# A change to a kernel

A Trainium2 kernel in raw Bass. Each change is traced through the code before it is run; then its result is given, and at the end why.

## The inputs

From the reference program:

~~~python
kernel_name = 'mk_adj_resnorm_d4_adj_r2_9e31ba'
~~~

The reference program's inputs, by name, type and shape:

~~~text
x: float32 [4096, 64]
adj: float32 [4096, 4096]
L0_gnn_W: float32 [64, 64]
L0_gnn_b: float32 [64]
L1_gnn_W: float32 [64, 64]
L1_gnn_att_self: float32 [8, 8]
L1_gnn_att_neigh: float32 [8, 8]
L1_gnn_bias: float32 [8, 8]
L2_gnn_weight: float32 [4, 64, 64]
~~~

## The kernel

This version passes the check below. Parts that the changes do not touch are left out, as marked.

~~~python
from contextlib import ExitStack
import concourse.bass as bass
from concourse import mybir
P = 128
F32, BF16 = mybir.dt.float32, mybir.dt.bfloat16
FP8, U8, I32 = mybir.dt.float8e4, mybir.dt.uint8, mybir.dt.int32
ALU = mybir.AluOpType
ACT = mybir.ActivationFunctionType
AX_X = mybir.AxisListType.X
RMAX = bass.bass_isa.ReduceOp.max
ONE_FP8 = 56.0
STEP = float(2.0 ** 60)
# ... lines 13 to 19 left out
class Chain:
    def __init__(self, eng, sem, passed=None):
        self.passed = passed
        self.eng, self.sem, self.n, self.loop = eng, sem, 0, 0
# ... lines 24 to 26 left out
    def wait(self):
        self.eng.wait_ge(self.sem, self.loop + self.n)
        if self.passed is not None:
            self.eng.sem_inc(self.passed, 1)
    def do(self, ins):
        self(ins)
        self.wait()
    def body(self, i, per):
        self.start, self.per, self.loop = self.n, per, i * per
    def end(self, count):
        assert self.n - self.start == self.per, (self.n - self.start, self.per)
        self.n, self.loop = self.start + self.per * count, 0
def graph_layers(nc, x, adj, w0, b0, w1, att_self, att_neigh, bias1, w2, out, sc_rows, sc_x):
    N, F = x.shape
    H, D = att_self.shape
    K = w2.shape[0]
    T = N // P
    TP = T // 2
    PAIRS = H // 2
    C = 2 * (D + 1)
    C3 = 3 * C
# ... lines 48 to 54 stand in the diff
    adj_t = adj.rearrange("(t p) n -> t p n", p=P)
    with ExitStack() as ctx:
        def sb(name, shape, dt=F32):
            return ctx.enter_context(nc.sbuf_tensor(name, shape, dt))
        def sem(name):
            return ctx.enter_context(nc.semaphore(name))
        adj8 = sb("adj8", [P, T, N], U8)
        big = sb("big", [P, 3 * N])
        feat = sb("feat", [P, T, F])
        aux = sb("aux", [P, 2 * T * C3], F32)
        r_h = sb("r_h", [P, 2, T, C])
        s_d = sb("s_d", [P, T, 2, D + 1])
        den = sb("den", [P, T, H])
        fac = sb("fac", [P, 4, T, H])
        n_cols = sb("n_cols", [P, 2, H, T])
        cols = sb("cols", [P, 2, 2 * T])
        n_cur, k_cur = cols[:, 0, :], cols[:, 1, :]
        g_val = sb("g_val", [P, T, 2, C])
        mask_4 = sb("mask_4", [P, N // 4])
        ident = sb("ident", [P, P])
        b0_b = sb("b0_b", [P, F])
        b1_b = sb("b1_b", [P, F])
        deg2 = sb("deg2", [P, 2, T])
        deg = sb("deg", [P, T])
        dinv = sb("dinv", [P, T])
# ... lines 80 to 86 stand in the diff
        stage = [big[:, NH * q:NH * (q + 1)] for q in range(4)]
        row_buf = [big[:, 2 * N + N // 4 * r:2 * N + N // 4 * (r + 1)] for r in range(4)]
        zeros = row_buf[0].bitcast(BF16)[:, 0:512]
        x_tr = adj8[:, T - 4:T, :].rearrange("p a n -> p (a n)").bitcast(F32)[:, 0:TP * P]
        xw = aux[:, 0:T * F].rearrange("p (t f) -> p t f", f=F)
        z_res = aux[:, T * F:T * F + 2 * F].rearrange("p (a f) -> p a f", f=F)
        z_part = aux[:, T * F + 2 * F:T * F + 5 * F].bitcast(BF16).rearrange("p (u q f) -> p u q f", u=2, q=3)
        x1 = big[:, N:N + T * F].rearrange("p (t f) -> p t f", f=F)
        work = big[:, 0:T * F].rearrange("p (t f) -> p t f", f=F)
        x1_b = work
        x1_tr = big[:, 2 * N:2 * N + TP * P]
        s_rows = big[0:8 * H, 2 * N + TP * P:2 * N + TP * P + T // 8 * P].rearrange("p (b c) -> p b c", c=P)
        s_row = [big[:, 0:N], big[:, N:2 * N]]
        mask = [big[:, 2 * N + N // 4 * r:2 * N + N // 4 * (r + 1)] for r in range(4)] + [mask_4[:, :]]
        g = aux[:, 0:T * C3].bitcast(BF16).rearrange("p (t e q c) -> p t e q c", t=T, e=2, q=3)
        g_next = aux[:, T * C3:2 * T * C3].bitcast(BF16).rearrange("p (t e q c) -> p t e q c", t=T, e=2, q=3)
        TF = T * F
        early = r_h[:, :, :, :].rearrange("p e t c -> p (e t c)")
# ... lines 105 to 117 stand in the diff
        w_zeroed = sem("w_zeroed")
        w_issued = sem("w_issued")
        stage_loaded = [sem(f"stage{q}_loaded") for q in range(4)]
        deg_ready = sem("deg_ready")
        stage_read_act = sem("stage_read_act")
        stage_read_dve = sem("stage_read_dve")
        const_ready = sem("const_ready")
        dve_did = sem("dve_did")
        act_passed = sem("act_passed")
        pe_passed = sem("pe_passed")
        pool_passed = sem("pool_passed")
        act_did = sem("act_did")
        pool_did = sem("pool_did")
        tr_done = sem("tr_done")
        tr_copied = sem("tr_copied")
        prod_done = sem("prod_done")
        prod_copied = sem("prod_copied")
        zero_ready = sem("zero_ready")
        dinv_ready = sem("dinv_ready")
# ... lines 137 to 160 left out
        row_free = [sem("row0_free"), sem("row1_free")]
# ... lines 162 to 168 left out
        g_made = sem("g_made")
        g_loaded = sem("g_loaded")
        sums_ready = sem("sums_ready")
        sums_used = sem("sums_used")
        x1_back = sem("x1_back")
# ... lines 174 to 200 stand in the diff
        def bcast(ap2, n):
            return ap2.unsqueeze(2).to_broadcast([P, ap2.shape[1], n])
        def row_of(pr, e):
            return 16 * pr + (64 if e == 0 else 16)
        def buffer_free(pr, k):
# ... lines 206 to 209 left out
        def prepare(eng, chain, pr, dst):
            fh = feat[:, :, bass.ds(pr * 2 * D, 2 * D)].rearrange("p t (e d) -> p t e d", e=2)
            for m, o in ((1, 0), (3, D + 1)):
                fm = fac[:, m, :, bass.ds(pr * 2, 2)]
                chain(eng.tensor_tensor(g_val[:, :, :, o:o + D], fh, fm.unsqueeze(3).to_broadcast([P, T, 2, D]), ALU.mult))
                chain(eng.tensor_copy(g_val[:, :, :, o + D], fm))
            chain.wait()
            chain.do(eng.tensor_copy(dst[:, :, :, 0, :], g_val[:, :, :, :]))
            chain.do(eng.tensor_tensor(g_val[:, :, :, :], g_val[:, :, :, :], dst[:, :, :, 0, :], ALU.subtract))
            chain.do(eng.tensor_copy(dst[:, :, :, 1, :], g_val[:, :, :, :]))
            chain.do(eng.tensor_tensor(g_val[:, :, :, :], g_val[:, :, :, :], dst[:, :, :, 1, :], ALU.subtract))
            return eng.tensor_copy(dst[:, :, :, 2, :], g_val[:, :, :, :])
        def combine(eng, chain, pr):
            a = fac[:, 0, :, bass.ds(pr * 2, 2)]
            c = fac[:, 2, :, bass.ds(pr * 2, 2)]
            for e in range(2):
                mb, md = r_h[:, e, :, 0:D + 1], r_h[:, e, :, D + 1:C]
                chain(eng.tensor_tensor(md, s_d[:, :, e, :], md, ALU.subtract))
                chain(eng.tensor_tensor(mb, mb, bcast(a[:, :, e], D + 1), ALU.mult))
            chain.wait()
            for e in range(2):
                md = r_h[:, e, :, D + 1:C]
                chain(eng.tensor_tensor(md, md, bcast(c[:, :, e], D + 1), ALU.mult))
            chain.wait()
            for e in range(2):
                mb, md = r_h[:, e, :, 0:D + 1], r_h[:, e, :, D + 1:C]
                chain(eng.tensor_tensor(feat[:, :, bass.ds((pr * 2 + e) * D, D)], mb[:, :, 0:D], md[:, :, 0:D], ALU.add))
                chain(eng.tensor_tensor(den[:, :, bass.ds(pr * 2 + e, 1)], mb[:, :, D:D + 1], md[:, :, D:D + 1], ALU.add))
            chain.wait()
        def divide(eng, chain, h0, h1):
            f = feat[:, :, h0 * D:h1 * D]
            f4 = f.rearrange("p t (h d) -> p t h d", d=D)
            chain.do(eng.tensor_tensor(f4, f4, den[:, :, h0:h1].unsqueeze(3).to_broadcast([P, T, h1 - h0, D]), ALU.mult))
            return eng.tensor_tensor(f, f, b1_b[:, h0 * D:h1 * D].unsqueeze(1).to_broadcast([P, T, (h1 - h0) * D]), ALU.add)
        @block.sync
        def _(sp):
            for m in range(2):
                sp.dma_start(feat[:, HALF * m:HALF * (m + 1), :], x_t[:, HALF * m:HALF * (m + 1), :]).then_inc(x_loaded[m], 16)
            sp.wait_ge(w_issued, 1)
            for q in range(4):
                sp.dma_start(stage[q], adj_t[q // 2][:, q % 2 * NH:(q % 2 + 1) * NH]).then_inc(stage_loaded[q], 16)
            with sp.Fori(1, HALF) as i:
                for q in range(4):
                    sp.wait_ge(stage_read_act, 4 * i + q - 3)
                    sp.wait_ge(stage_read_dve, 4 * i + q - 3)
                    sp.dma_start(stage[q], adj_t[bass.ds(2 * i + q // 2, 1), :, q % 2 * NH:(q % 2 + 1) * NH].rearrange("a p n -> (a p) n"))\
                        .then_inc(stage_loaded[q], 16)
            def store_x1(b):
                sp.wait_ge(x1_ready, b + 1)
                sp.dma_start(sc_x_t[:, 8 * b:8 * b + 8, :], x1[:, 8 * b:8 * b + 8, :]).then_inc(x1_stored, 16)
            s_of_head = sc_rows.rearrange("(t h) c -> h t c", h=H)
            row_of_tiles = [row.rearrange("p (t c) -> p t c", c=P) for row in s_row]
            def store_s(b):
                sp.wait_ge(srow_copied, b + 1)
                sp.dma_start(sc_rows[8 * H * b:8 * H * (b + 1), :], s_rows[:, b, :]).then_inc(srow_stored, 16)
            def load_s(b):
                sp.dma_start(row_of_tiles[0][:, 8 * b:8 * b + 8, :], s_of_head[0:1, 8 * b:8 * b + 8, :].to_broadcast([P, 8, P]))\
# ... lines 267 to 269 left out
            sp.wait_ge(srow_stored, 16)
            sp.wait_ge(x1_ready, 2)
# ... lines 272 to 276 left out
            sp.wait_ge(srow_stored, 48)
            load_s(2)
            sp.wait_ge(x1_ready, 4)
            store_s(3)
            load_s(1)
            sp.wait_ge(srow_stored, 64)
            load_s(3)
            store_x1(3)
            sp.wait_ge(x1_stored, 64)
            sp.wait_ge(tr_done, 2 * GROUPS)
            sp.dma_start(row_of_tiles[1], s_of_head[1:2, :, :].to_broadcast([P, T, P])).then_inc(row_loaded[1], 16)
            with sp.Fori(1, PAIRS) as pr:
                for e in range(2):
                    sp.wait_ge(row_free[e], 2 * pr)
                    sp.dma_start(row_of_tiles[e], s_of_head[bass.ds(2 * pr + e, 1), :, :].to_broadcast([P, T, P])).then_inc(row_loaded[e], 16)
# ... lines 292 to 299 stand in the diff
            sp.wait_ge(out_stored, 16 * len(L3_STEPS))
        @block.gpsimd
        def _(pool):
            chain = Chain(pool, pool_did, pool_passed)
            pool.sem_inc(sums_used, 1)
            chain.do(nc.gpsimd.memset(ident[:, :], 0.0))
            nc.gpsimd.affine_select(out=ident[:, :], in_=ident[:, :], compare_op=ALU.not_equal, fill=1.0,
                                    base=0, pattern=[[-1, P]], channel_multiplier=1).then_inc(const_ready, 1)
            pool.wait_ge(prod_copied, GROUPS)
            with pool.Fori(0, HALF) as i:
                chain.body(i, 2 * 7)
                for u in range(2):
                    t = bass.ds(2 * i + u, 1)
                    pool.wait_ge(rows_free, 2 * i + u + 3)
                    pool.wait_ge(dinv_ready, 2 * i + u + 1)
                    pool.sem_inc(pool_passed, 1)
                    chain.do(nc.gpsimd.tensor_tensor(xw[:, t, :], xw[:, t, :], dinv[:, t].unsqueeze(2).to_broadcast([P, 1, F]), ALU.mult))
                    chain.do(nc.gpsimd.tensor_copy(z_part[:, u, 0:1, :], xw[:, t, :]))
                    chain.do(nc.gpsimd.tensor_tensor(z_res[:, 0:1, :], xw[:, t, :], z_part[:, u, 0:1, :], ALU.subtract))
                    chain.do(nc.gpsimd.tensor_copy(z_part[:, u, 1:2, :], z_res[:, 0:1, :]))
                    chain.do(nc.gpsimd.tensor_tensor(z_res[:, 1:2, :], z_res[:, 0:1, :], z_part[:, u, 1:2, :], ALU.subtract))
                    nc.gpsimd.tensor_copy(z_part[:, u, 2:3, :], z_res[:, 1:2, :]).then_inc(z_ready, 1)
                    chain.do(nc.gpsimd.tensor_tensor(xw[:, t, :], xw[:, t, :], dinv[:, t].unsqueeze(2).to_broadcast([P, 1, F]), ALU.mult))
                    chain.do(nc.gpsimd.tensor_tensor(xw[:, t, :], xw[:, t, :], b0_b[:, :].unsqueeze(1), ALU.add))
                chain.end(HALF)
            pool.sem_inc(zb_ready, 1)
# ... lines 326 to 328 left out
            with pool.Fori(0, PAIRS - 1) as pr:
                chain.body(pr, 8 + 10)
                pool.wait_ge(g_loaded, pr + 1)
                prepare(nc.gpsimd, chain, pr + 1, g_next).then_inc(g_made, 1)
                pool.wait_ge(sums_ready, pr + 1)
                combine(nc.gpsimd, chain, pr)
                pool.sem_inc(sums_used, 1)
                chain.end(PAIRS - 1)
            pool.wait_ge(g_loaded, PAIRS)
# ... lines 338 to 345 stand in the diff
            act.wait_ge(w_zeroed, 1)
            for e in range(2):
                rows = slice(e * F, (e + 1) * F)
                act.dma_start(w0_d[rows, e * F:(e + 1) * F], w0).then_inc(w_loaded, 16)
                act.dma_start(w1_d[rows, e, 0:F], w1).then_inc(w_loaded, 16)
            act.dma_start(b0_b[:, :], b0.rearrange("(a n) -> a n", a=1).to_broadcast([P, F])).then_inc(w_loaded, 16)
            act.dma_start(b1_b[:, :], bias1.rearrange("h d -> (h d)").rearrange("(a n) -> a n", a=1).to_broadcast([P, F])).then_inc(w_loaded, 16)
            for m, att in enumerate((att_self, att_neigh)):
                act.dma_start(g_val[:, 0:4, :, :].rearrange("p t e c -> p (t e c)")[:, m * F:(m + 1) * F],
                              att.rearrange("h d -> (h d)").rearrange("(a n) -> a n", a=1).to_broadcast([P, F])).then_inc(w_loaded, 16)
            act.sem_inc(w_issued, 1)
            chain.do(nc.scalar.activation(root[:, 0:1], epsc[:, 0:1], ACT.Sqrt))
            def copy_transposed(dst, g, n):
                act.wait_ge(tr_done, n)
                nc.scalar.activation(dst[:, 4 * g * P:4 * (g + 1) * P], bank[4 + g % 2][:, :], ACT.Copy).then_inc(tr_copied, 1)
            for grp in range(GROUPS):
                copy_transposed(x_tr, grp, grp + 1)
            act.wait_ge(prod_done, GROUPS)
            def rows8(j, u, n):
                for c in range(2):
                    act.wait_ge(stage_loaded[2 * u + c], 16 * n)
                    nc.scalar.activation(adj8[:, bass.ds(j, 1), c * NH:(c + 1) * NH].rearrange("p a n -> p (a n)"), stage[2 * u + c],
                                         ACT.Copy, scale=ONE_FP8).then_inc(stage_read_act, 1)
                act.wait_ge(deg_ready, j + 1)
                nc.scalar.activation(root[:, bass.ds(j, 1)], deg[:, bass.ds(j, 1)], ACT.Sqrt, bias=1.0, scale=1.0 / ONE_FP8).then_inc(root_ready, 1)
            with act.Fori(0, HALF) as i:
                for u in range(2):
                    rows8(2 * i + u, u, i + 1)
            def norm_root(n, t0, t1):
                act.wait_ge(var_ready, n)
                nc.scalar.activation(root[:, t0:t1], stat[:, t0:t1], ACT.Sqrt, bias=epsc[:, 0:1], scale=1.0 / F).then_inc(std_ready, 1)
            def square(src, dst, n, b):
                act.wait_ge(centred, n)
                nc.scalar.activation(dst[:, 8 * b:8 * b + 8, :], src[:, 8 * b:8 * b + 8, :], ACT.Square).then_inc(squared, 1)
            def evacuate(b):
                for t in range(8 * b, 8 * b + 8):
                    nc.scalar.activation(work[:, t, :], bank[b][:, t % 8 * F:(t % 8 + 1) * F], ACT.Copy, scale=dinv[:, t:t + 1])\
# ... lines 383 to 385 left out
            for b in range(GROUPS + 2):
# ... lines 387 to 394 left out
                if 1 <= b <= GROUPS:
                    norm_root(b, 8 * b - 8, 8 * b)
                    copy_transposed(x1_tr, b - 1, GROUPS + b)
                if 2 <= b:
                    act.wait_ge(srow_done, b - 1)
                    nc.scalar.activation(s_rows[:, b - 2, :], bank[b - 2][0:8 * H, 0:P], ACT.Copy).then_inc(srow_copied, 1)
# ... lines 401 to 406 left out
            with act.Fori(0, PAIRS) as pr:
                chain.body(pr, 1)
                chain.do(nc.scalar.activation(k_cur, n_cols[:, 1, bass.ds(2 * pr, 2), :].rearrange("p h t -> p (h t)"), ACT.Copy))
                chain.end(PAIRS)
                for e in range(2):
                    act.wait_ge(row_loaded[e], row_of(pr, e))
                    mine = [k for k in range(e * T, (e + 1) * T) if not on_dve(k)]
                    for k in mine:
                        act.wait_ge(mask_free, buffer_free(pr, k))
                        act.sem_inc(act_passed, 1)
                        nc.scalar.activation(mask[k % RING].bitcast(FP8), s_row[e], ACT.Sigmoid,
# ... lines 418 to 465 stand in the diff
        @block.tensor
        def _(pe):
            pe.sem_inc(rows_free, 4)
            pe.sem_inc(mask_free, RING)
            pe.sem_inc(acc_free, 1)
            pe.sem_inc(sd_free, 2)
            def transpose_group(src, dst, g):
                for k in range(4):
                    t = 8 * g + 2 * k
                    last = nc.tensor.transpose(dst[:, k * P:(k + 1) * P], src[:, t:t + 2, :].rearrange("p a f -> p (a f)"), ident[:, :])
                return last
            pe.wait_ge(const_ready, 1)
            for grp in range(GROUPS + 1):
                if grp < GROUPS:
                    if grp % (GROUPS // 2) == 0:
                        pe.wait_ge(x_loaded[grp // (GROUPS // 2)], 16)
                    if grp >= 2:
                        pe.wait_ge(tr_copied, grp - 1)
                    transpose_group(feat, bank[4 + grp % 2], grp).then_inc(tr_done, 1)
                if grp >= 1:
                    j = grp - 1
# ... lines 487 to 491 left out
                    for k in range(4):
                        last = nc.tensor.matmul(bank[6 + j % 2][:, k * P:(k + 1) * P], x_tr[:, (4 * j + k) * P:(4 * j + k + 1) * P], w0_d[:, :],
                                                start=True, stop=True)
                    last.then_inc(prod_done, 1)
            pe.wait_ge(zero_ready, 1)
            for b in range(4):
                nc.tensor.matmul(bank[b][:, :], zeros[:, 0:P], zeros, start=True, stop=False, skip_group_check=True)\
                    .then_inc(prod_done, 1)
            with pe.Fori(0, T // 4) as i:
                for u in range(4):
                    pe.wait_ge(z_ready, 4 * i + u + 1)
                    pe.sem_inc(pe_passed, 1)
                    for it in range(T):
                        for q in range(3):
                            last = nc.tensor.matmul(bank[it // 8][:, (it % 8) * F:(it % 8 + 1) * F],
                                                    row_buf[u].bitcast(FP8)[:, it * P:(it + 1) * P], z_part[:, u % 2, q, :],
                                                    start=False, stop=False, skip_group_check=True)
                        if it % 8 == 7 and it < T - 1:
                            last.then_inc(bank_summed, 1)
                    last.then_inc(rows_free, 1)
# ... lines 512 to 516 left out
            for b in range(GROUPS):
                pe.wait_ge(x1_ready, b + 1)
                pe.wait_ge(tr_copied, GROUPS + b - 1)
                transpose_group(x1, bank[4 + b % 2], b).then_inc(tr_done, 1)
# ... lines 521 to 523 left out
                for k in range(4):
                    if b >= 1 and k % 2 == 0:
                        pe.wait_ge(feat_copied, 2 * b - 1 + k // 2)
                    last = nc.tensor.matmul(bank[6 + k // 2][:, k % 2 * 2 * FN:(k % 2 + 1) * 2 * FN], x1_tr[:, (4 * b + k) * P:(4 * b + k + 1) * P],
                                            w1_d[:, :, :].rearrange("p e n -> p (e n)"), start=True, stop=True)
                    if k % 2 == 1:
                        last.then_inc(feat_done, 1)
            transpose_s(GROUPS - 1)
            pe.wait_ge(srow_copied, 4)
            with pe.Fori(0, PAIRS) as pr:
                pe.wait_ge(g_loaded, pr + 1)
                for k in range(STEPS):
                    e, jt, t = k // T, k % T, k // 2
                    pe.wait_ge(mask_ready, STEPS * pr + k + 1)
                    pe.sem_inc(pe_passed, 1)
                    m8 = mask[k % RING].bitcast(FP8)
                    for it in range(T):
                        c0 = it % PER_BANK * C3
                        if jt == 0 and it == 2 * PER_BANK:
                            pe.wait_ge(acc_free, 2 * pr + e + 1)
                            pe.sem_inc(pe_passed, 1)
                        last = nc.tensor.matmul(bank[SUM_BANKS[e][it // PER_BANK]][:, c0:c0 + C3], m8[:, it * P:(it + 1) * P],
                                                g[:, jt, e, :, :].rearrange("p q c -> p (q c)"),
                                                start=(jt == 0 and it % PER_BANK == 0), stop=(jt == T - 1), skip_group_check=True)
                    last.then_inc(mask_free, 1)
                    if k % 4 == 0:
                        pe.wait_ge(sd_free, HALF * pr + t // 2 + 1)
                        pe.sem_inc(pe_passed, 1)
                    for j in range(k % 2 * HALF, k % 2 * HALF + HALF):
                        last = nc.tensor.matmul(bank[4 + t // 2 % 2][:, t % 2 * C3:(t % 2 + 1) * C3].rearrange("p (m c) -> p m c", c=D + 1),
                                                adj8[:, j, t * P:(t + 1) * P].bitcast(FP8),
                                                g[:, j, :, :, D + 1:C].rearrange("p e q c -> p (e q) c"),
# ... lines 556 to 616 stand in the diff
            v = nc.vector
# ... lines 618 to 625 stand in the diff
            dve.wait_ge(w_loaded, 16 * 8)
            att_b = g_val[:, 0:4, :, :].rearrange("p t e c -> p (t e c)")
            for m in range(2):
                for e in range(2):
                    rows = slice(e * F, (e + 1) * F)
                    tmp = g_val[rows, 4:6, :, :].rearrange("p t e c -> p (t e c)")[:, 0:F]
                    chain.do(v.tensor_tensor(tmp, w1_d[rows, e, 0:F], att_b[rows, m * F:(m + 1) * F], ALU.mult))
                    chain.do(v.tensor_reduce(w1_d[rows, e, F + m * H:F + (m + 1) * H],
                                             tmp.rearrange("p (h d) -> p h d", d=D), AX_X, ALU.add))
            dve.sem_inc(w1_ready, 1)
            for grp in range(GROUPS):
                dve.wait_ge(prod_done, grp + 1)
                v.tensor_copy(xw[:, 8 * grp:8 * grp + 8, :].rearrange("p a f -> p (a f)"), bank[6 + grp % 2][:, :]).then_inc(prod_copied, 1)
            dve.wait_ge(prod_copied, GROUPS)
            dve.wait_ge(prod_done, GROUPS + 4)
            def split(dst, val, res):
                chain.do(v.tensor_copy(dst[0], val))
                chain.do(v.tensor_tensor(res, val, dst[0], ALU.subtract))
                chain.do(v.tensor_copy(dst[1], res))
                chain.do(v.tensor_tensor(res, res, dst[1], ALU.subtract))
                return v.tensor_copy(dst[2], res)
            def cast_rows(j, r, n, first=False):
                dve.wait_ge(rows_free, j + 1)
                for c in range(2):
                    q = r % 2 * 2 + c
                    dve.wait_ge(stage_loaded[q], 16 * n)
                    v.tensor_scalar(row_buf[r][:, c * NH // 4:(c + 1) * NH // 4].bitcast(U8), stage[q], ONE_FP8, 0.0, ALU.mult, ALU.add,
                                    accum_out=deg2[:, c, bass.ds(j, 1)]).then_inc(stage_read_dve, 1)
# ... lines 654 to 656 left out
                v.tensor_tensor(deg[:, bass.ds(j, 1)], deg2[:, 0, bass.ds(j, 1)], deg2[:, 1, bass.ds(j, 1)], ALU.add).then_inc(deg_ready, 1)
            def inverse_root(j):
                dve.wait_ge(root_ready, j + 1)
                v.reciprocal(dinv[:, bass.ds(j, 1)], root[:, bass.ds(j, 1)]).then_inc(dinv_ready, 1)
            cast_rows(0, 0, 1, first=True)
            with dve.Fori(0, T // 4 - 1) as i:
                for r in range(1, 5):
                    cast_rows(4 * i + r, r % 4, 2 * i + r // 2 + 1)
            for r in range(1, 4):
                cast_rows(T - 4 + r, r, HALF - 2 + r // 2 + 1)
# ... lines 667 to 669 left out
            def layer_norm(dst, val, tmp, t0, t1):
# ... lines 671 to 675 left out
                v.tensor_reduce(st, tmp, AX_X, ALU.add).then_inc(var_ready, 1)
# ... lines 677 to 679 left out
            def centre(val, b):
                val, st = val[:, 8 * b:8 * b + 8, :], stat[:, 8 * b:8 * b + 8]
                chain.do(v.tensor_reduce(st, val, AX_X, ALU.add))
                v.scalar_tensor_tensor(val, bcast(st, F), -1.0 / F, val, ALU.mult, ALU.add).then_inc(centred, 1)
            def square_sums(sq, b, n):
                dve.wait_ge(squared, n)
                v.tensor_reduce(stat[:, 8 * b:8 * b + 8], sq[:, 8 * b:8 * b + 8, :], AX_X, ALU.add).then_inc(var_ready, 1)
# ... lines 687 to 693 left out
            for b in range(GROUPS + 2):
                if b < GROUPS:
                    t0, t1 = 8 * b, 8 * b + 8
# ... lines 697 to 700 left out
                    else:
                        dve.wait_ge(l0_evacuated, t1 - 8)
# ... lines 703 to 718 left out
            chain.wait()
            s_f, n_f = fac[:, 0, :, :], fac[:, 1, :, :]
            v.tensor_reduce(nmax[:, 0, :], n_f.rearrange("p t h -> p h t"), AX_X, ALU.max).then_inc(nmax_part, 1)
# ... lines 722 to 726 left out
            v.tensor_scalar(fac[:, 3, :, :], fac[:, 1, :, :], SLOPE, None, ALU.mult).then_inc(exp_in, 1)
# ... lines 728 to 730 left out
            v.tensor_scalar(fac[:, 0, :, :], fac[:, 0, :, :], 0.0, 1.0 - SLOPE, ALU.min, ALU.mult).then_inc(exp_in, 1)
# ... lines 732 to 734 left out
            def evac_head(pr, e, part):
                for m in (2 * part, 2 * part + 1):
                    t0, t1 = m * PER_BANK, min(T, (m + 1) * PER_BANK)
# ... lines 738 to 742 left out
            def evac_sd(pr, m):
                dve.wait_ge(sd_done, HALF * pr + m + 1)
# ... lines 745 to 763 left out
            def finish_tail(pr):
                evac_head(pr, 1, 0)
                chain.wait()
                dve.wait_ge(acc_free, 2 * pr + 3)
                dve.wait_ge(sd_free, HALF * pr + HALF + 2)
                dve.sem_inc(sums_ready, 1)
            def finish_head(pr, e):
                dve.wait_ge(sd_done, HALF * pr + HALF // 2 * (e + 1))
                evac_head(pr, e, 1)
            def begin(pr):
                v.tensor_copy(n_cur, n_cols[:, 0, bass.ds(2 * pr, 2), :].rearrange("p h t -> p (h t)")).then_inc(cols_ready, 1)
# ... lines 775 to 779 left out
            def steps(pr, k0, k1, done=(first,)):
                for k in range(k0, k1):
# ... lines 782 to 787 left out
                    if k in (T, STEPS):
                        dve.wait_ge(cmp_dve, nd * pr + sum(mine_of[:k]))
                        dve.sem_inc(row_free[k // T - 1], 1)
# ... lines 791 to 800 left out
            with dve.Fori(0, PAIRS - 1) as pr:
                chain.body(pr, 2 * 3)
# ... lines 803 to 805 left out
                evac_sd(pr, HALF - 1)
                steps(pr + 1, 2, 4)
                finish_tail(pr)
                chain.end(PAIRS - 1)
            steps(PAIRS - 1, 4, 8)
            v.reciprocal(den[:, :, 0:H - 2], den[:, :, 0:H - 2]).then_inc(den_inverted, 1)
            steps(PAIRS - 1, 8, STEPS + 1)
            finish_head(PAIRS - 1, 1)
            evac_sd(PAIRS - 1, HALF - 1)
            finish_tail(PAIRS - 1)
            dve.wait_ge(exp_out, 2)
            dve.wait_ge(sums_used, PAIRS)
            combine(v, chain, PAIRS - 1)
            chain.do(v.reciprocal(den[:, :, H - 2:H], den[:, :, H - 2:H]))
# ... lines 820 to 826 stand in the diff
                    chain.do(v.scalar_tensor_tensor(fg, fg, 0.0, x1_b[:, t0:t1, :], ALU.max, ALU.add))
# ... lines 828 to 878 stand in the diff
                    chain.do(v.tensor_tensor(tmp, x3, x3, ALU.mult))
                    v.tensor_reduce(st, tmp, AX_X, ALU.add).then_inc(var_ready, 1)
                    norms[0] += 1
                if 2 in stages:
# ... lines 883 to 912 stand in the diff
                chain.do(v.tensor_reduce(stat[:, t0:t1], ax, AX_X, ALU.add))
                chain.do(v.tensor_tensor(y, y, bcast(stat[:, t0:t1], F), ALU.subtract))
                layer_norm(x3, y, ax, t0, t1).then_inc(out_ready, 1)
_INS = ['x', 'adj', 'L0_gnn_W', 'L0_gnn_b', 'L1_gnn_W', 'L1_gnn_att_self', 'L1_gnn_att_neigh', 'L1_gnn_bias', 'L2_gnn_weight']
def kernel(**inputs):
# ... lines 918 to 934 left out
~~~

## The check

Each version is built for the chip and then run in the instruction-level simulator with its race detector on. The run must end, and the outputs must be finite and agree with the reference within bounds. A version can fail by a data race, a semaphore race, a deadlock, NaN or inf, wrong values, a read of memory that it has not written, or a refusal by the build. The simulator fills memory that was never written with NaN and refuses most reads of bytes that still belong to an earlier tile. The race detector takes semaphore waits and drains, with what follows from them, as order. Queue order serves between TensorE's matmuls and transposes, except in the row-tile case below; on another engine it does not order a compute instruction's write after an earlier compute instruction's read, whatever the distance. It also counts as data races, when nothing orders them, two engines on one PSUM bank and 32-partition quadrant, reads included; two matmuls from different row tiles of one tiling mode into one bank and quadrant; and two Pool instructions in which different Q7 cores both read or both write the same 16 partitions, the cores being counted from each operand's start partition. A wait on an engine's compute instruction covers its earlier compute instructions. Most reads of SBUF or PSUM bytes last written under another tensor's name are refused, padding included.

## Change 1, to the kernel above

~~~diff
--- before.py
+++ after.py
@@ -48,7 +48,7 @@
     PER_BANK = 512 // C3
     FN = F + 2 * H
     STEPS = 2 * T
-    assert (N, F, H * D) == (4096, 64, F)
+    assert (N, F, H * D, K) == (4096, 64, F, 4)
     x_t = x.rearrange("(t p) f -> p t f", p=P)
     out_t = out.rearrange("(t p) f -> p t f", p=P)
     sc_x_t = sc_x.rearrange("(p t) f -> p t f", p=P)
@@ -80,7 +80,6 @@
         root = sb("root", [P, T])
         stat = sb("stat", [P, T])
         nmax = sb("nmax", [P, 2, H])
-        coef = sb("coef", [P, K])
         epsc = sb("epsc", [P, 1])
         bank = [ctx.enter_context(nc.psum_tensor(f"bank{b}", [P, 512], F32)) for b in range(8)]
         NH = N // 2
@@ -105,13 +104,11 @@
         w0_d = early[:, 0:2 * F]
         w1_d = early[:, 2 * F:2 * F + 2 * FN].rearrange("p (e n) -> p e n", e=2)
         w2_d = aux[:, T * F + 8:T * F + 8 + K * 2 * F].rearrange("p (k o) -> p k o", k=K)
-        xt2 = g_val[:, :, :, :].rearrange("p t e c -> p (t e c)")[:, 0:2 * P].rearrange("p (a c) -> p a c", a=2)
         xt8 = g_val[:, :, :, :].rearrange("p t e c -> p (t e c)")[:, 0:8 * P].rearrange("p (a c) -> p a c", a=2)
-        def term(k):
-            return big[:, k * TF:(k + 1) * TF].rearrange("p (t f) -> p t f", f=F)
-        t_cur, t_old, t_new = term(0), term(1), term(2)
+        acc = big[:, 0:3 * TF].rearrange("p (m t f) -> p m t f", m=K - 1, f=F)
         parts = big[:, 3 * TF:3 * TF + 3 * TF // 2].bitcast(BF16).rearrange("p (t q f) -> p t q f", q=3, f=F)
         parts_new = big[:, 3 * TF + 3 * TF // 2:6 * TF].bitcast(BF16).rearrange("p (t q f) -> p t q f", q=3, f=F)
+        b_3 = big[:, 3 * TF + 3 * TF // 2:3 * TF + 3 * TF // 2 + TF].rearrange("p (t f) -> p t f", f=F)
         scratch = aux[:, 0:T * F].rearrange("p (t f) -> p t f", f=F)
         x_loaded = [sem("x0_loaded"), sem("x1_loaded")]
         w_loaded = sem("w_loaded")
@@ -174,27 +171,25 @@
         den_inverted = sem("den_inverted")
         divided = sem("divided")
         w2_zeroed = sem("w2_zeroed")
-        old_zeroed = sem("old_zeroed")
         w2_loaded = sem("w2_loaded")
-        terms_ready = sem("terms_ready")
+        rhs_ready = sem("rhs_ready")
         x2_ready = sem("x2_ready")
         rest_ready = sem("rest_ready")
         rest2_ready = sem("rest2_ready")
         part_cast = [sem(f"part{q}_cast") for q in range(3)]
-        cur_ready = sem("cur_ready")
-        shifted = sem("shifted")
+        b3_done = sem("b3_done")
+        b3_copied = sem("b3_copied")
+        u_done = sem("u_done")
+        u_copied = sem("u_copied")
         sp_done = sem("sp_done")
         sp_free = sem("sp_free")
-        new_ready = sem("new_ready")
         xt_done = sem("xt_done")
         xt_copied = sem("xt_copied")
-        y_added = sem("y_added")
         out_ready = sem("out_ready")
         out_stored = sem("out_stored")
         block = ctx.enter_context(nc.Block())
         SUM_BANKS = (2, 3, 0, 1), (6, 7, 0, 1)
-        SP_BANKS = 4, 5, 7
-        L3_BANKS = 4, 5, 7, 0, 1, 2
+        SP_BANKS = 4, 5, 6, 7, 0, 1
         HALF = T // 2
         GROUPS = T // 8
         L3_STEPS = [(t, t + 4) for t in range(0, T - 4, 4)] + [(T - 4, T - 2), (T - 2, T)]
@@ -292,8 +287,9 @@
             sp.wait_ge(row_free[0], 2 * PAIRS)
             sp.dma_start(x1_b, sc_x_t).then_inc(x1_back, 16)
             sp.wait_ge(w2_zeroed, 1)
-            for e in range(2):
-                sp.dma_start(w2_d[e * F:(e + 1) * F, :, e * F:(e + 1) * F], w2.rearrange("k i o -> i k o")).then_inc(w2_loaded, 16)
+            for m in range(K):
+                for e in range(2):
+                    sp.dma_start(w2_d[e * F:(e + 1) * F, m, e * F:(e + 1) * F], w2[K - 1 - m]).then_inc(w2_loaded, 16)
             for m, (t0, t1) in enumerate(L3_STEPS):
                 sp.wait_ge(out_ready, m + 1)
                 sp.dma_start(out_t[:, t0:t1, :], feat[:, t0:t1, :]).then_inc(out_stored, 16)
@@ -338,8 +334,6 @@
             nc.gpsimd.memset(w2_d, 0.0).then_inc(w2_zeroed, 1)
             pool.wait_ge(den_inverted, 1)
             divide(nc.gpsimd, chain, 0, H - 2).then_inc(divided, 1)
-            pool.wait_ge(row_free[0], 2 * PAIRS)
-            nc.gpsimd.memset(t_old, 0.0).then_inc(old_zeroed, 1)
         @block.scalar
         def _(act):
             chain = Chain(act, act_did, act_passed)
@@ -418,48 +412,48 @@
                                              bias=k_cur[:, k:k + 1], scale=STEP, saturate=False).then_inc(cmp_act, 1)
                     act.wait_ge(cmp_act, na * pr + sum(not on_dve(k) for k in range((e + 1) * T)))
                     act.sem_inc(row_free[e], 1)
-            def copy_xt(n, k):
-                act.wait_ge(xt_done, n + 1)
-                nc.scalar.activation(xt2[:, k % 2, :], bank[6][:, 0:P], ACT.Copy).then_inc(xt_copied, 1)
+            def copy_xt8(j):
+                act.wait_ge(xt_done, j + 1)
+                nc.scalar.activation(xt8[:, j % 2, :], bank[6][:, :], ACT.Copy).then_inc(xt_copied, 1)
+            def copy_b3(j):
+                act.wait_ge(b3_done, j + 1)
+                nc.scalar.activation(b_3[:, 8 * j:8 * j + 8, :], bank[7][:, :].rearrange("p (t f) -> p t f", f=F), ACT.Copy)\
+                    .then_inc(b3_copied, 1)
+            def copy_u(j):
+                for k in range(4 * j, 4 * j + 4):
+                    act.wait_ge(u_done, k + 1)
+                    nc.scalar.activation(acc[:, :, 2 * k:2 * k + 2, :].rearrange("p m a f -> p m (a f)"),
+                                         bank[k % 4][:, 0:3 * P].rearrange("p (m c) -> p m c", m=3), ACT.Copy).then_inc(u_copied, 1)
             def cast_part(q, b, src, ready, n):
                 act.wait_ge(ready, n)
                 nc.scalar.activation(parts[:, 8 * b:8 * b + 8, q, :], src[:, 8 * b:8 * b + 8, :], ACT.Copy).then_inc(part_cast[q], 1)
             chain.do(nc.scalar.activation(root[:, 0:1], epsc[:, 0:1], ACT.Sqrt))
-            for b in range(GROUPS + 3):
+            for b in range(GROUPS + 4):
+                if 2 <= b < GROUPS + 2:
+                    copy_xt8(b - 2)
                 if b < GROUPS:
                     square(feat, scratch, GROUPS + b + 1, b)
+                if 2 <= b < GROUPS + 2:
+                    copy_b3(b - 2)
                 if 1 <= b <= GROUPS:
                     norm_root(GROUPS + b, 8 * b - 8, 8 * b)
-                if 2 <= b <= GROUPS + 1:
-                    act.wait_ge(xt_done, b - 1)
-                    nc.scalar.activation(xt8[:, b % 2, :], bank[6 + b % 2][:, :], ACT.Copy).then_inc(xt_copied, 1)
-                    cast_part(1, b - 2, scratch, rest_ready, b - 1)
-                if 3 <= b:
-                    cast_part(2, b - 3, scratch, rest2_ready, b - 2)
-                if b == GROUPS:
+                if 2 <= b < GROUPS + 2:
+                    cast_part(0, b - 2, b_3, b3_copied, b - 1)
+                if 3 <= b < GROUPS + 3:
+                    cast_part(1, b - 3, scratch, rest_ready, b - 2)
+                if 4 <= b:
+                    cast_part(2, b - 4, scratch, rest2_ready, b - 3)
+                if b == GROUPS + 1:
                     act.wait_ge(part_cast[2], GROUPS // 2)
-                    act.sem_inc(terms_ready, 1)
-                if 1 <= b <= GROUPS:
-                    cast_part(0, b - 1, feat, x2_ready, b)
-                    t0, t1 = 8 * b - 8, 8 * b
-                    nc.scalar.activation(t_cur[:, t0:t1, :], feat[:, t0:t1, :], ACT.Copy).then_inc(cur_ready, 1)
-            act.wait_ge(cur_ready, GROUPS)
-            act.wait_ge(old_zeroed, 1)
-            act.sem_inc(shifted, 1)
+                    act.sem_inc(rhs_ready, 1)
+                if 3 <= b < GROUPS + 2:
+                    copy_u(b - 3)
             for q in range(3):
                 act.wait_ge(part_cast[q], GROUPS)
-            act.sem_inc(terms_ready, 1)
-            with act.Fori(0, K - 2) as p:
-                for k in range(TP):
-                    copy_xt(TP * p + GROUPS + k, k)
-                act.wait_ge(new_ready, TP * p + TP)
-                nc.scalar.activation(t_old, t_cur, ACT.Copy).then_inc(shifted, 1)
-                act.wait_ge(shifted, 2 * p + 2)
-                nc.scalar.activation(t_cur, t_new, ACT.Copy).then_inc(shifted, 1)
-            for k in range(TP):
-                copy_xt(TP * (K - 2) + GROUPS + k, k)
-                if k % 4 == 2 and k >= 6:
-                    norm_root(2 * GROUPS + k // 4, 2 * k - 12, 2 * k - 4)
+            act.sem_inc(rhs_ready, 1)
+            copy_u(GROUPS - 1)
+            for b in range(GROUPS - 1):
+                norm_root(2 * GROUPS + b + 1, 8 * b, 8 * b + 8)
             norm_root(3 * GROUPS, T - 8, T)
             for m, (t0, t1) in enumerate(L3_STEPS):
                 norm_root(3 * GROUPS + m + 1, t0, t1)
@@ -556,61 +550,43 @@
                                                 start=(j == 0), stop=(j == T - 1))
                     if k % 4 == 3:
                         last.then_inc(sd_done, 1)
-            def transpose_pair(src, n, k):
-                pe.wait_ge(xt_copied, n)
-                nc.tensor.transpose(bank[6][:, 0:P], src[:, 2 * k:2 * k + 2, :].rearrange("p a f -> p (a f)"),
-                                    ident[:, :]).then_inc(xt_done, 1)
-            def add_product(w, n, k):
-                pe.wait_ge(xt_copied, n + 1)
-                nc.tensor.matmul(bank[k // 4][:, k % 4 * P:(k % 4 + 1) * P], xt2[:, k % 2, :], w,
-                                 start=False, stop=False, skip_group_check=True).then_inc(y_added, 1)
-            def spmm_part(it, n, jt0, jt1, banks=SP_BANKS):
-                ring = len(banks)
+            def spmm_part(it, n, jt0, jt1):
+                ring = len(SP_BANKS)
                 if jt0 == 0 and it >= ring:
                     pe.wait_ge(sp_free, n + it - ring + 1)
                     pe.sem_inc(pe_passed, 1)
                 for jt in range(jt0, jt1):
-                    last = nc.tensor.matmul(bank[banks[it % ring]][:, 0:3 * F], adj8[:, jt, it * P:(it + 1) * P].bitcast(FP8),
+                    last = nc.tensor.matmul(bank[SP_BANKS[it % ring]][:, 0:3 * F], adj8[:, jt, it * P:(it + 1) * P].bitcast(FP8),
                                             parts[:, jt, :, :].rearrange("p q f -> p (q f)"), start=(jt == 0), stop=(jt == T - 1))
                 if jt1 == T:
                     last.then_inc(sp_done, 1)
-            def spmm_first(p, ends, banks):
+            def spmm_pass(p, ends):
                 for m, end in enumerate(ends):
-                    pe.wait_ge(terms_ready, 2 * p + m + 1)
+                    pe.wait_ge(rhs_ready, 2 * p + m + 1)
                     pe.sem_inc(pe_passed, 1)
-                    for it in range(len(banks)):
-                        spmm_part(it, T * p, ends[m - 1] if m else 0, end, banks)
-            pe.wait_ge(w2_loaded, 32)
-            for grp in range(GROUPS + 1):
-                if grp < GROUPS:
-                    pe.wait_ge(x2_ready, grp + 1)
-                    if grp >= 2:
-                        pe.wait_ge(xt_copied, grp - 1)
-                    transpose_group(feat, bank[6 + grp % 2], grp).then_inc(xt_done, 1)
-                if grp >= 1:
-                    j = grp - 1
-                    pe.wait_ge(xt_copied, j + 1)
-                    for k in range(4):
-                        last = nc.tensor.matmul(bank[j][:, k * P:(k + 1) * P], xt8[:, j % 2, k * P:(k + 1) * P], w2_d[:, 0, :],
-                                                start=(k == 0), stop=False, skip_group_check=True)
-                    last.then_inc(y_added, 1)
-            def cheb_pass(p, w):
-                spmm_first(p, (HALF, T), SP_BANKS)
-                for k in range(TP + 2):
-                    for it in range(2 * k, min(2 * k + 2, T)):
-                        if it >= len(SP_BANKS):
-                            spmm_part(it, T * p, 0, T)
-                    if k >= 2:
-                        add_product(w, TP * p + GROUPS + k - 2, k - 2)
-                    if 1 <= k <= TP:
-                        pe.wait_ge(new_ready, TP * p + k)
-                        transpose_pair(t_new, TP * p + GROUPS + k - 1, k - 1)
+                    for it in range(len(SP_BANKS)):
+                        spmm_part(it, T * p, ends[m - 1] if m else 0, end)
+                for it in range(len(SP_BANKS), T):
+                    spmm_part(it, T * p, 0, T)
+            pe.wait_ge(w2_loaded, 2 * K * 16)
+            for j in range(GROUPS):
+                pe.wait_ge(x2_ready, j + 1)
+                transpose_group(feat, bank[6], j).then_inc(xt_done, 1)
+                pe.wait_ge(xt_copied, j + 1)
+                if j >= 1:
+                    pe.wait_ge(b3_copied, j)
+                for k in range(4):
+                    last = nc.tensor.matmul(bank[7][:, k * P:(k + 1) * P], xt8[:, j % 2, k * P:(k + 1) * P], w2_d[:, 0, :], start=True, stop=True)
+                last.then_inc(b3_done, 1)
+                for k in range(4):
+                    if j >= 1:
+                        pe.wait_ge(u_copied, 4 * j + k - 3)
+                    nc.tensor.matmul(bank[k][:, 0:3 * P], xt8[:, j % 2, k * P:(k + 1) * P], w2_d[:, 1:K, :].rearrange("p m o -> p (m o)"),
+                                     start=True, stop=True).then_inc(u_done, 1)
             with pe.Fori(0, K - 2) as p:
-                cheb_pass(p, w2_d[:, bass.ds(p + 1, 1), :].rearrange("p a n -> p (a n)"))
-            cheb_pass(K - 2, w2_d[:, K - 1, :])
-            spmm_first(K - 1, (HALF, T - 8, T), L3_BANKS)
-            for it in range(len(L3_BANKS), T):
-                spmm_part(it, T * (K - 1), 0, T, L3_BANKS)
+                spmm_pass(p, (HALF, T))
+            spmm_pass(K - 2, (HALF, T))
+            spmm_pass(K - 1, (HALF, T - 8, T))
         @block.vector
         def _(dve):
             chain = Chain(dve, dve_did)
@@ -618,8 +594,6 @@
             for buf in (w0_d[:, :], w1_d[:, :, :]):
                 chain(v.memset(buf, 0.0))
             chain(v.memset(epsc[:, :], EPS))
-            chain(v.memset(coef[:, 0:1], 1.0))
-            chain(v.memset(coef[:, 1:K], 2.0))
             chain.wait()
             dve.sem_inc(w_zeroed, 1)
             v.memset(zeros, 0.0).then_inc(zero_ready, 1)
@@ -820,7 +794,7 @@
             chain.do(divide(v, chain, H - 2, H))
             dve.wait_ge(divided, 1)
             dve.wait_ge(x1_back, 16)
-            for b in range(GROUPS + 3):
+            for b in range(GROUPS + 4):
                 if b < GROUPS:
                     t0, t1 = 8 * b, 8 * b + 8
                     fg = feat[:, t0:t1, :]
@@ -828,51 +802,51 @@
                     centre(feat, b)
                 if 1 <= b <= GROUPS:
                     square_sums(scratch, b - 1, GROUPS + b)
-                if 2 <= b <= GROUPS + 1:
-                    t0, t1 = 8 * b - 16, 8 * b - 8
-                    dve.wait_ge(part_cast[0], b - 1)
-                    v.tensor_tensor(scratch[:, t0:t1, :], feat[:, t0:t1, :], parts[:, t0:t1, 0, :], ALU.subtract).then_inc(rest_ready, 1)
-                if 3 <= b:
+                if 3 <= b < GROUPS + 3:
                     t0, t1 = 8 * b - 24, 8 * b - 16
-                    dve.wait_ge(part_cast[1], b - 2)
+                    dve.wait_ge(part_cast[0], b - 2)
+                    v.tensor_tensor(scratch[:, t0:t1, :], b_3[:, t0:t1, :], parts[:, t0:t1, 0, :], ALU.subtract).then_inc(rest_ready, 1)
+                if 4 <= b:
+                    t0, t1 = 8 * b - 32, 8 * b - 24
+                    dve.wait_ge(part_cast[1], b - 3)
                     v.tensor_tensor(scratch[:, t0:t1, :], scratch[:, t0:t1, :], parts[:, t0:t1, 1, :], ALU.subtract).then_inc(rest2_ready, 1)
                 if 1 <= b <= GROUPS:
                     scale_rows(feat, feat, b - 1, GROUPS + b).then_inc(x2_ready, 1)
+            dve.wait_ge(u_copied, TP)
+            chain(v.tensor_tensor(acc[:, 1, :, :], acc[:, 1, :, :], b_3, ALU.subtract))
+            chain(v.tensor_tensor(acc[:, 2, :, :], acc[:, 2, :, :], feat[:, :, :], ALU.add))
+            chain.wait()
             dve.wait_ge(part_cast[2], GROUPS)
             res = aux[:, 0:4 * F].rearrange("p (a f) -> p a f", f=F)
-            def new_pair(p, k, scale):
+            def new_pair(p, k, scale, dst):
                 for a in range(2):
                     dve.wait_ge(sp_done, T * p + 2 * k + a + 1)
-                    v.tensor_reduce(res[:, a, :], bank[SP_BANKS[(2 * k + a) % 3]][:, 0:3 * F].rearrange("p (q f) -> p f q", q=3), AX_X, ALU.add)\
+                    v.tensor_reduce(res[:, a, :], bank[SP_BANKS[(2 * k + a) % 6]][:, 0:3 * F].rearrange("p (q f) -> p f q", q=3), AX_X, ALU.add)\
                         .then_inc(sp_free, 1)
-                if k == 0:
-                    dve.wait_ge(xt_done, TP * p + GROUPS)
-                    dve.wait_ge(shifted, 2 * p + 1)
                 dve.wait_ge(sp_free, T * p + 2 * k + 2)
-                v.scalar_tensor_tensor(t_new[:, 2 * k:2 * k + 2, :], res[:, 0:2, :], scale, t_old[:, 2 * k:2 * k + 2, :],
-                                       ALU.mult, ALU.subtract).then_inc(new_ready, 1)
-                dve.wait_ge(new_ready, TP * p + k + 1)
+                u_p = acc[:, bass.ds(p, 1), 2 * k:2 * k + 2, :].rearrange("p m a f -> p (m a) f")
+                chain.do(v.scalar_tensor_tensor(u_p if dst is None else dst, res[:, 0:2, :], scale, u_p, ALU.mult, ALU.add))
+                return u_p
             with dve.Fori(0, K - 2) as p:
-                chain.body(p, TP * 5 + 2)
+                chain.body(p, TP * 6 + 2)
                 for k in range(TP):
-                    new_pair(p, k, coef[:, bass.ds(p, 1)])
+                    b_pair = new_pair(p, k, 2.0, None)
                     dst = parts_new
                     if k == TP - 1:
                         dst = parts
                         chain.do(v.tensor_copy(parts[:, 0:HALF, :, :], parts_new[:, 0:HALF, :, :]))
-                        dve.sem_inc(terms_ready, 1)
+                        dve.sem_inc(rhs_ready, 1)
                         chain(v.tensor_copy(parts[:, HALF:T - 2, :, :], parts_new[:, HALF:T - 2, :, :]))
-                    chain.do(split([dst[:, 2 * k:2 * k + 2, q, :] for q in range(3)], t_new[:, 2 * k:2 * k + 2, :], res[:, 2:4, :]))
-                dve.sem_inc(terms_ready, 1)
+                    chain.do(split([dst[:, 2 * k:2 * k + 2, q, :] for q in range(3)], b_pair, res[:, 2:4, :]))
+                dve.sem_inc(rhs_ready, 1)
                 chain.end(K - 2)
+            chain.do(v.tensor_tensor(acc[:, 2, :, :], acc[:, 2, :, :], acc[:, 0, :, :], ALU.subtract))
             def x3_tiles(b, stages):
                 t0, t1 = 8 * b, 8 * b + 8
                 x3, tmp, st = feat[:, t0:t1, :], scratch[:, 8:16, :], stat[:, t0:t1]
                 dst = parts_new if b < GROUPS // 2 else parts
                 hi, mid, lo = [dst[:, t0:t1, q, :] for q in range(3)]
                 if 0 in stages:
-                    dve.wait_ge(y_added, TP * (K - 2) + GROUPS + t1 // 2)
-                    chain.do(v.tensor_tensor(x3, bank[b][:, :].rearrange("p (t f) -> p t f", f=F), x3, ALU.add))
                     chain.do(v.tensor_reduce(st, x3, AX_X, ALU.add))
                     chain.do(v.scalar_tensor_tensor(x3, bcast(st, F), -1.0 / F, x3, ALU.mult, ALU.add))
                 if 1 in stages:
@@ -883,30 +857,29 @@
                     dve.wait_ge(std_ready, 2 * GROUPS + b + 1)
                     chain.do(v.reciprocal(st, root[:, t0:t1]))
                     chain.do(v.tensor_tensor(x3, x3, bcast(st, F), ALU.mult))
+                if 3 in stages:
                     chain.do(v.tensor_copy(hi, x3))
                     chain.do(v.tensor_tensor(tmp, x3, hi, ALU.subtract))
-                if 3 in stages:
                     chain.do(v.tensor_copy(mid, tmp))
                     chain.do(v.tensor_tensor(tmp, tmp, mid, ALU.subtract))
                     chain.do(v.tensor_copy(lo, tmp))
             for k in range(TP):
-                new_pair(K - 2, k, 2.0)
-                if k >= 5:
-                    if k == TP - 1:
-                        chain.do(v.tensor_copy(parts[:, 0:HALF, :, :], parts_new[:, 0:HALF, :, :]))
-                        dve.sem_inc(terms_ready, 1)
-                    x3_tiles((k - 5) // 4, [(k - 5) % 4])
-            x3_tiles(GROUPS - 2, [3])
-            dve.sem_inc(terms_ready, 1)
+                new_pair(K - 2, k, 1.0, feat[:, 2 * k:2 * k + 2, :])
+                if k == TP - 1:
+                    chain.do(v.tensor_copy(parts[:, 0:HALF, :, :], parts_new[:, 0:HALF, :, :]))
+                    dve.sem_inc(rhs_ready, 1)
+                if k >= 4:
+                    x3_tiles((k - 4) // 4, [(k - 4) % 4])
+            dve.sem_inc(rhs_ready, 1)
             x3_tiles(GROUPS - 1, range(4))
-            dve.sem_inc(terms_ready, 1)
+            dve.sem_inc(rhs_ready, 1)
             for t0, t1 in L3_STEPS:
-                x3, ax, y = feat[:, t0:t1, :], t_new[:, t0:t1, :], t_old[:, t0:t1, :]
+                x3, ax, y = feat[:, t0:t1, :], acc[:, 1, t0:t1, :], acc[:, 0, t0:t1, :]
                 chain.do(v.tensor_scalar(y, x3, -0.1, 1.0, ALU.mult, ALU.add))
                 chain.do(v.tensor_tensor(y, y, x3, ALU.add))
                 for it in range(t0, t1):
                     dve.wait_ge(sp_done, T * (K - 1) + it + 1)
-                    v.tensor_reduce(t_new[:, it, :], bank[L3_BANKS[it % 6]][:, 0:3 * F].rearrange("p (q f) -> p f q", q=3), AX_X, ALU.add)\
+                    v.tensor_reduce(acc[:, 1, it, :], bank[SP_BANKS[it % 6]][:, 0:3 * F].rearrange("p (q f) -> p f q", q=3), AX_X, ALU.add)\
                         .then_inc(sp_free, 1)
                 dve.wait_ge(sp_free, T * (K - 1) + t1)
                 chain.do(v.scalar_tensor_tensor(ax, ax, 0.01, x3, ALU.mult, ALU.mult))
~~~

### Trace

1. The diff in order.
 - The assert adds K = 4, and `coef` goes.
 - Views: `acc` = big[0:3TF], `b_3` over the start of `parts_new`, `xt2`/`t_cur`/`t_old`/`t_new` gone.
 - Semaphores: `rhs_ready`, `b3_done`, `b3_copied`, `u_done`, `u_copied` replace `terms_ready`, `cur_ready`, `shifted`, `new_ready`, `y_added`.
 - `SP_BANKS` becomes 4, 5, 6, 7, 0, 1.
 - The w2 load becomes eight DMAs, in reversed weight order.
 - Pool drops the `t_old` memset.
 - ACT gets `copy_xt8`, `copy_b3`, `copy_u` and a loop one trip longer.
 - PE gets a projection loop on banks 6, 7 and 0..3, then four `spmm_pass` calls.
 - DVE: `b_3` split, `acc` fix-ups, new `new_pair`, x3 staging moved, output stage on `acc`.

2. Algebra. `w2[K - 1 - m]` puts W3, W2, W1, W0 in slots 0..3. b_3 = X·W3, and `acc` 0, 1, 2 hold X·W2, X·W1, X·W0. DVE subtracts `b_3` from acc[1] and adds `feat` to acc[2]. Pass 0 gives b2 = u2 + 2Lb3, pass 1 gives b1 = u1 - b3 + 2Lb2. Then acc[2] -= acc[0], and pass 2 gives u0 + x2 - b2 + Lb1. This is the reverse recurrence for the Chebyshev sum plus the residual; the values agree.

3. Layout. T = 32, F = 64, so TF = 2048 and big has 12288 = 6TF columns. `acc` is 0..3TF, `parts` 3TF..4.5TF, `parts_new` 4.5TF..6TF, `b_3` 4.5TF..5.5TF. Does `copy_u` overwrite `x1_b` (big[0:TF]) too early? `copy_u(j)` waits on `u_done`, which follows PE's `x2_ready >= j + 1`, and that DVE increment follows the read of `x1_b` block j. Closed. Does `parts_new` overwrite `b_3`? DVE first writes it after `dve.wait_ge(part_cast[2], GROUPS)` and after the fix-up's `chain.wait()`; the ACT casts that read `b_3` precede that. Closed.

4. w2 load: eight DMAs of 16 give 128, and PE waits for `2 * K * 16` = 128. The full count means that the data has landed. Closed.

5. Does the projection deadlock? PE j = 0 needs x2_ready 1, then xt_copied 1 (ACT trip b = 2). At j = 1 the u products need u_copied 1..4, which `copy_u(0)` gives at b = 3; that trip begins with `copy_xt8(1)`, whose transpose PE issues before those waits. At j = 3, xt_done 4 is met in b = 5, b3_copied 3 came in b = 4, and u_copied 9..12 come from `copy_u(2)` at the end of b = 5. In b = 5, `cast_part(1, 2)` needs rest_ready 3, which DVE gives after part_cast[0] 3 from b = 4; `cast_part(2, 1)` needs rest2_ready 2, which follows part_cast[1] 2, also from b = 4. No cycle.

6. `rhs_ready` counts: ACT adds 2, the DVE loop adds 2 × 2, and the tail adds 3, for 9. PE waits 1, 2; 3, 4; 5, 6; 7, 8, 9. DVE's third increment follows `sp_done` of pass 0, hence both ACT increments. Counts agree.

7. Chain count per DVE trip: `new_pair` 1 plus split 5 is 6, times TP, plus two copies: `TP * 6 + 2`. Agrees.

8. Bank handover into pass 0. The last projection trip, j = 3, writes u products to `bank[k][:, 0:3 * P]` for k = 0..3, giving u_done 13..16. Its waits `pe.wait_ge(u_copied, 4 * j + k - 3)` are 9..12, so they cover only the j = 2 copies. After this loop PE enters `spmm_pass(0, (HALF, T))`.
 For m = 0 it waits `rhs_ready >= 1`, then runs it = 0..5 with jt 0..16 on banks 4, 5, 6, 7, 0, 1. The guard `if jt0 == 0 and it >= ring` is false for it = 0..5. So it = 4 writes bank 0 and it = 5 writes bank 1, both with `start=(jt == 0)`.

9. Which reads of those banks are complete by then?
 - Bank 6: PE itself waited for xt_copied 4. Closed.
 - Bank 7: ACT's `cast_part(0, 3, b_3, b3_copied, 4)` in b = 5 waits for b3_copied 4 before the first `act.sem_inc(rhs_ready, 1)`. Closed.
 - Banks 0 and 1: the j = 3 products are read by `copy_u(GROUPS - 1)`, k = 12 and 13. In ACT's program that call stands after the loop, after `act.wait_ge(part_cast[q], GROUPS)` and after the second `act.sem_inc(rhs_ready, 1)`.
 Neither `rhs_ready` value therefore covers these reads. In the loop, `copy_u(b - 3)` for b = 3..5 reaches only j = 2.

10. Could another wait close it? `u_copied` is awaited at 16 only by DVE (`dve.wait_ge(u_copied, TP)`), before its first `new_pair`. PE's next wait on DVE work in pass 0 is `sp_free`, at it = 6, after the bank 0 and 1 writes. Nothing between PE's matmul for it = 4 and ACT's copy of u 12 orders the two.
 They touch the same bytes: 192 columns of spmm output inside the 384 columns of u. By the Trainium skill's PSUM page, a TensorE write and a ScalarE read on one bank and quadrant need a semaphore, and the hardware does not arbitrate.

11. The first `rhs_ready` comes in b = 5, with `copy_u(2)`, trips 6 and 7 and their casts still ahead of `copy_u(3)`. PE holds rhs_ready 1 once u_copied 12 is reached and soon writes bank 0. The read is likely to come after 16 jt steps of overwriting, so tiles 24..27 of `acc` would also be wrong.

12. Remaining places. Ring reuse in later passes: `sp_free >= T*p + it - 5` covers the reduce of it - 6, and each next pass starts after all 32 reduces. The x3 stages: b = 2 writes `parts` only at k = 15, after every sp_done. `norm_root` indices 2G+1..3G match the four var_ready increments. These hold.

13. Forecast: no deadlock or build refusal is seen. The unordered pair on banks 0 and 1, PE's pass 0 write against ACT's `copy_u(3)` read, exists on every schedule, so the race detector should report it before any comparison of the values it spoils.

Verdict before the run: it fails with a data race (chance of passing: 4 in 100).

### Result

The version failed with a data race.

~~~text
PsumBankConflict: PSUM bank conflict (core 0): PE WRITE(bank0) and the earlier Activation READ(bank0) both use PSUM bank 0, partitions 0-31, and nothing orders them: the earlier instruction is Activation instruction #350 and engine PE is only synchronized with Activation instructions through #346.
Prior Instruction I-917 : ACT Activation wait:S[u_done]>=13 out=[dt.float32@big_set+1536:[[12288, 128], [2048, 3], [1, 128]]] in=[dt.float32@bank0_set:[[512, 128], [1, 384]], 0, 1, 0] func=ActivationFunctionType.Copy  update:S[u_copied]++1
Current Instruction I-5037 :  PE Matmult out=[dt.float32@bank0_set:[[512, 128], [1, 192]]] in=[dt.bfloat16@big_set+12288:[[24576, 128], [1, 192]], dt.float8e4@adj8_set+512:[[131072, 128], [1, 128]]] start_tensor_calc=True stop_tensor_calc=False tile_size=(128, 128) tile_position=(0, 0) 
~~~

## Trying a fix

Steps 8 to 10 found this fault: Activation #350, `I-917` with `u_done` >= 13, is the copy of u 12; PE's `I-5037` overwrites `bank0` for it = 4, synchronized only through #346. PE must see `u_copied` reach TP before pass 0, covering bank 1 too.

~~~diff
--- before.py
+++ after.py
@@ -584,4 +584,5 @@
                     nc.tensor.matmul(bank[k][:, 0:3 * P], xt8[:, j % 2, k * P:(k + 1) * P], w2_d[:, 1:K, :].rearrange("p m o -> p (m o)"),
                                      start=True, stop=True).then_inc(u_done, 1)
+            pe.wait_ge(u_copied, TP)
             with pe.Fori(0, K - 2) as p:
                 spmm_pass(p, (HALF, T))
~~~

ACT raises `u_copied` exactly TP = 16 times, so the wait covers every u copy from banks 0 to 3. `copy_u(GROUPS - 1)` needs only projection products, and the casts before it need no sparse product, so no cycle forms. PE gives up the possible start of pass 0 between the two `rhs_ready` counts. The remaining risk is a later fault hidden by this one; the counts and buffer handovers recounted in the printed passes agree. Chance of passing: 86 in 100.

The patched version passed the check.

The run confirms that one `pe.wait_ge(u_copied, TP)` before the passes lets the check pass; it was not run on a chip. The patch cures the fault, though "must" in "PE must see `u_copied` reach TP" is false: 14 covers banks 0 and 1. It gives up PE's start of pass 0 on the first `rhs_ready`. Moving `copy_u(2)` and then `copy_u(GROUPS - 1)` before that increment, with the wait kept, might restore it; that is not run. Moving `copy_u(GROUPS - 1)` alone would deadlock, since PE's j = 3 products wait for the copies of `copy_u(2)`, which stands after the increment.

## Why change 1 failed

The deciding rule is in the message and on the Trainium skill's PSUM page: two engines on one bank and quadrant need an order. Before the change, passes before the last used banks 4, 5 and 7 for sparse sums. The last pass took banks 0 to 2 only after `terms_ready` increments that followed DVE's reads of them in `x3_tiles`. On a chip, PE may overwrite unread products, or raise a collision.

The trace in hindsight. Steps 8 to 10 decided it. Step 11's guess that ACT's read would come after the overwriting is not borne out: the message names ACT's read as the earlier instruction and PE's first matmul on bank 0 as the current one. The bank 1 pair of step 9 follows from the same lines but is not named by the message. No values were compared in the failing run, so the wrong tiles 24 to 27 that step 11 expects are not shown. Step 2's residual sum rests partly on left-out lines, and the patched version supports it in the simulator.

To carry over. When a change adds PSUM banks to a ring that an earlier phase also uses, check for each shared bank that a wait before the ring's first write to that bank covers the earlier phase's last evacuation of it, since in-loop waits may lag one trip.
